# A change to a kernel

A Trainium2 kernel in raw Bass. Each change is traced through the code before it is run; then its result is given, and at the end why.

## The inputs

From the reference program:

~~~python
kernel_name = 'mk_gnn_resnorm_d2_gnn_r8_6a9ec3'
~~~

The reference program's inputs, by name, type and shape:

~~~text
x: float32 [6250, 128]
src: int32 [100000]
dst: int32 [100000]
edge_attr_2: float32 [100000, 2]
edge_attr_8: float32 [100000, 8]
L0_gnn_Wq: float32 [128, 128]
L0_gnn_bq: float32 [128]
L0_gnn_Wk: float32 [128, 128]
L0_gnn_bk: float32 [128]
L0_gnn_Wv: float32 [128, 128]
L0_gnn_bv: float32 [128]
L0_gnn_Wo: float32 [128, 128]
L0_gnn_bo: float32 [128]
L1_gnn_eW1: float32 [258, 128]
L1_gnn_eb1: float32 [128]
L1_gnn_eW2: float32 [128, 128]
L1_gnn_eb2: float32 [128]
L1_gnn_nW1: float32 [256, 128]
L1_gnn_nb1: float32 [128]
L1_gnn_nW2: float32 [128, 128]
L1_gnn_nb2: float32 [128]
~~~

## The kernel

This version passes the check below. Parts that the changes do not touch are left out, as marked.

~~~python
from contextlib import ExitStack
import concourse.bass as bass
from concourse import mybir
ALU = mybir.AluOpType
ACT = mybir.ActivationFunctionType
AX_X = mybir.AxisListType.X
F32 = mybir.dt.float32
BF16 = mybir.dt.bfloat16
I32 = mybir.dt.int32
P = 128
N = 6250
E = 100000
# ... lines 13 to 15 left out
NW = -(-N // P)
NP = NW * P
LAST = N - (NW - 1) * P
ET = 784
LASTE = E - (P - 1) * ET
G = 4
NT = -(-(E // P + NW) // (2 * G)) * 2 * G
SLOTS = NT * P
PAIRS = NT // (2 * G)
R = 16
C_ATTR, C_DST, C_SL, C_ID = 8, 10, 11, 12
WC = NW + 1
NOSLOT = float(1 << 27)
CHUNKS = P // H
CT = NT // CHUNKS
LINE = CT * P
ACC = 4
AROWS = NP + P
ZC = 10
BIG = float(2 ** 100)
EPS = 1e-5
MARK = 1.1
# ... lines 38 to 43 stand in the diff
    return [stack.enter_context(nc.semaphore(n)) for n in names.split()]
class Epoch(ExitStack):
    def __init__(self):
        super().__init__()
# ... lines 48 to 52 left out
def wait_count(eng, sem, count):
    if not isinstance(count, int) or count > 0:
        eng.wait_ge(sem, count)
def constants(c):
    nc, k = c.nc, c.stack
    sb = lambda n, s, d: k.enter_context(nc.sbuf_tensor(n, s, d))
# ... lines 59 to 64 left out
    c.win = {"src": sb("win_src", [1, NT], I32)}
# ... lines 66 to 70 left out
    (s_set, s_lane) = semaphores(nc, c.sems, "const_set lane_number")
    with ExitStack() as t:
        ii = t.enter_context(nc.sbuf_tensor("iota_int", [P, P], I32))
        li = t.enter_context(nc.sbuf_tensor("lane_int", [P, 1], I32))
# ... lines 75 to 108 left out
def load_edges(c, a, e):
    nc = c.nc
    s_def, s_ids, s_win, s_lane = semaphores(nc, c.sems, "defaults_set ids_in window_of lane_of")
    c.s_rfill, c.s_azero = semaphores(nc, c.stack, "records_filled sums_zeroed")
    s_zero, s_rcopy = semaphores(nc, c.sems, "fill_zeroed record_parts")
    e.s_in, e.s_tail = semaphores(nc, c.stack, "edges_in tails_set")
    tail = slice(P - 32, P)
    with nc.Block() as block:
        @block.gpsimd
        def _(pool):
            pool.memset(e.ids["src"][tail, LASTE:ET], NW * P).then_inc(s_def, 1)
            pool.memset(e.ids["dst"][tail, LASTE:ET], 0).then_inc(s_def, 1)
            pool.memset(e.attr[tail, LASTE * 2:ET * 2], 0.0).then_inc(e.s_tail, 1)
# ... lines 122 to 165 left out
def each_pair(eng, step, lead=0, lag=0):
    for i in range(-lead, 2):
        for b in range(2):
            step(i, b)
    with eng.Fori(2, IT // 2 - 2) as i:
        for b in range(2):
            step(i, b)
    for i in range(IT // 2 - 2, IT // 2 + lag):
        for b in range(2):
            step(i, b)
# ... lines 176 to 179 left out
def count_nodes(c, e):
    nc = c.nc
    s_win, s_lane, s_mm, s_step, s_turn, s_past, s_row, s_cnt, s_pre = semaphores(
        nc, c.sems, "count_windows count_lanes counted base_step ends_turned tile_past tile_windows "
        "node_counts nodes_before")
    s_z, s_f, s_io, s_rec = semaphores(nc, c.sems, "zero_set float_masks tile_iota record_attrs")
    with ExitStack() as t:
        sb = lambda n, s, d: t.enter_context(nc.sbuf_tensor(n, s, d))
# ... lines 188 to 207 left out
        with nc.Block() as block:
# ... lines 209 to 214 left out
            def _(pool):
                pool.memset(zero[:, :], 0.0).then_inc(s_z, 1)
                pool.memset(endc[:, :], 1e9).then_inc(s_z, 1)
# ... lines 218 to 220 left out
                pool.memset(e.start[:, NW:WC], NOSLOT).then_inc(s_z, 1)
            @block.scalar
            def _(act):
                act.activation(onef[:, :], c.ones[:, :], ACT.Copy).then_inc(s_f, 1)
                act.activation(trif[:, :], c.tri[:, :], ACT.Copy).then_inc(s_f, 1)
                act.wait_ge(e.s_in, 64)
                act.activation(e.rec[:, :, 0:H], e.mask[:, :].rearrange("p (t h) -> p t h", h=H), ACT.Copy).then_inc(s_rec, 1)
                act.activation(e.rec[:, :, C_ATTR:C_ATTR + 2], e.attr[:, :].rearrange("p (t h) -> p t h", h=2),
                               ACT.Copy).then_inc(s_rec, 1)
            @block.vector
            def _(dve):
# ... lines 232 to 242 left out
                dve.wait_ge(s_mm, IT + 1)
                dve.tensor_copy(hist[:, :], ps_c[:, 0:NW]).then_inc(s_cnt, 1)
                dve.wait_ge(s_pre, 1)
                step(dve.tensor_scalar(cnti[:, :], ps_n[:, 0:NW], float(P - 1), None, ALU.add))
# ... lines 247 to 250 left out
                step(dve.tensor_scalar(base[:, :], til[:, :], float(P), None, ALU.mult))
                dve.tensor_tensor(e.start[:, 0:NW], ps_n[:, 256:256 + NW], base[:, :], ALU.add)
                dve.wait_ge(s_turn, 1)
                dve.wait_ge(s_z, 3)
# ... lines 255 to 257 left out
                for j in range(2):
                    dve.wait_ge(s_row, j + 1)
                    dve.tensor_scalar(c.win["src"][0:1, j * HT:(j + 1) * HT], ps_w[j][0:1, 0:HT], float(NW - 1), None,
                                      ALU.min)
            @block.tensor
            def _(pe):
                pe.wait_ge(s_z, 1)
                pe.wait_ge(s_f, 2)
# ... lines 266 to 274 left out
                each_pair(pe, count)
# ... lines 276 to 280 left out
                pe.transpose(ps_e[0:NW, 0:P], ends[:, :], c.ident[:, :]).then_inc(s_turn, 1)
                for j in range(2):
                    pe.wait_ge(s_past, 1)
                    pe.matmul(ps_w[j][:, 0:HT], c.ones[:, :], past[:, j * HT:(j + 1) * HT],
                              start=True, stop=True).then_inc(s_row, 1)
# ... lines 286 to 295 stand in the diff
    with ExitStack() as t:
        sb = lambda n, s, d: t.enter_context(nc.sbuf_tensor(n, s, d))
        ohl = sb("place_oh", [P, 2, P, PG], BF16)
        ohw = sb("place_ohw", [P, 2, PG, WC], BF16)
# ... lines 300 to 304 left out
        slot = sb("slot", [P, PG], F32)
        sloti = sb("sloti", [P, PG], I32)
        tile = sb("slot_tile_16", [P, PG], I32)
        mul = sb("slot_mul", [P, PG], I32)
# ... lines 309 to 316 stand in the diff
        bk = sb("b_qkv_rows", [P, 3 * F], BF16)
        xt = sb("xt", [P, P], F32)
        kt = sb("k_rows", [P, F], F32)
        pst = t.enter_context(nc.psum_tensor("ps_place_t", [P, PG * P], BF16))
# ... lines 321 to 325 left out
        with nc.Block() as block:
            @block.sync
            def _(sp):
                for j, (m, v) in enumerate((("WqT", "bq"), ("WkT", "bk"), ("WvT", "bv"))):
                    sp.dma_start(w[:, j * F:(j + 1) * F], a[m]).then_inc(s_w, 16)
                    sp.dma_start(bias[:, j * F:(j + 1) * F], row_vector(a[v], F)).then_inc(s_w, 16)
                def load(win, cols=P):
                    wait_count(sp, s_mm, win)
                    sp.dma_start(xt[:, 0:cols], a["xT"][:, bass.ds(win * P, cols)]).then_inc(s_x, 16)
                def store(win):
                    sp.wait_ge(s_k, win + 1)
                    sp.dma_start(c.k_dram[bass.ds(win * P, P), :], kt[:, :]).then_inc(s_kout, 16)
# ... lines 338 to 351 left out
            def _(dve):
# ... lines 353 to 383 left out
                def finish(i, b):
# ... lines 385 to 388 left out
                    ahead, half, there = pair_at(i, b, 2)
                    if there:
                        windows(ahead, half)
                    dve.tensor_reduce(slot[:, :], own[:, :, :], AX_X, ALU.add).then_inc(s_red, 1)
                    dve.wait_ge(s_red, g + 1)
                    dve.tensor_copy(sloti[:, :], slot[:, :]).then_inc(s_int, 1)
# ... lines 395 to 399 left out
                    dve.scalar_tensor_tensor(out=lane[:, :], in0=tile[:, :], scalar=-float(P // CHUNKS), in1=slot[:, :],
                                             op0=ALU.mult, op1=ALU.add).then_inc(s_lane, 1)
                    dve.wait_ge(s_mul, g + 1)
                    dve.tensor_scalar(chunk[:, :], mul[:, :], 20, None, ALU.arith_shift_right).then_inc(s_chunk, 1)
                    dve.wait_ge(s_lane, g + 1)
                    dve.scalar_tensor_tensor(out=line[:, :], in0=lane[:, :], scalar=float(NT), in1=tile[:, :],
# ... lines 406 to 413 stand in the diff
                        at, half, there = pair_at(i, b, by)
                        if there:
                            work(at, half)
                    if isinstance(i, int) and i == -1:
# ... lines 418 to 420 left out
                def bias_rows_of_qkv():
                    dve.wait_ge(s_w, 96)
# ... lines 423 to 437 left out
                each_pair(dve, step, lead=1)
            @block.scalar
            def _(act):
                def turned(i, b):
                    g = 2 * i + b
                    act.wait_ge(s_tr, g + 1)
                    wait_count(act, s_slots, g - 1)
                    act.activation(lt[:, b].rearrange("p k n -> p (k n)"), pst[:, :], ACT.Copy).then_inc(s_lt, 1)
                def window(win):
                    act.wait_ge(s_mm, win + 1)
                    cols = bass.ds(win * F, F)
# ... lines 449 to 451 left out
                    act.activation(kt[:, :], psx[:, F:2 * F], ACT.Copy).then_inc(s_k, 1)
                def step(i, b):
                    if b == 0 and (not isinstance(i, int) or 0 <= i < NW):
                        window(i)
                    later, half, there = pair_at(i, b, 2)
# ... lines 457 to 460 left out
            def _(pe):
                def project(win):
                    pe.wait_ge(s_w, 96)
# ... lines 464 to 466 left out
                    wait_count(pe, s_k, win)
                    pe.matmul(psx[:, 0:3 * F], c.ones[:, :], bk[:, :], start=True, stop=False)
                    pe.matmul(psx[:, 0:3 * F], xt[:, :], w[:, :], start=False, stop=True).then_inc(s_mm, 1)
                def turn(i, b):
# ... lines 471 to 475 left out
                    ins.then_inc(s_tr, 1)
# ... lines 477 to 503 left out
                def step(i, b):
                    here = pair_at(i, b, 0)[2]
                    ahead, half, any_ahead = pair_at(i, b, 1)
                    later, later_half, any_later = pair_at(i, b, 2)
                    if any_ahead:
                        count(ahead, half)
                        gram(ahead, half)
# ... lines 511 to 513 left out
                        project(i)
                    if any_later:
                        turn(later, later_half)
                each_pair(pe, step, lead=1)
# ... lines 518 to 542 stand in the diff
def each_group(eng, step, lead=0, lag=0, groups=NG, rings=1):
    for g in range(-lead, rings * RING):
        step(g, g % RING)
    with eng.Fori(rings, groups // RING - 1) as i:
        for r in range(RING):
            step(RING * i + r, r)
    for g in range(groups - RING, groups + lag):
        step(g, g % RING)
def group_at(g, r, by, groups=NG):
    there = not isinstance(g, int) or 0 <= g + by < groups
    return g + by, (r + by) % RING, there
def ring_count(g, r, each):
    return (g - r + RING) * (each // RING)
def load_windows(eng, c, regs, side, g, n=1):
    eng.reg_load(regs[:n * G], c.win[side][0:1, bass.ds(g * G, n * G)])
    return [eng.snap(r, min_val=0, max_val=NW - 1) for r in regs[:n * G]]
def lane_onehot(dve, c, t0, n, out):
    return dve.tensor_tensor(out, c.iotab[:, :, 0:n], c.lane[:, bass.ds(t0, n)].unsqueeze(1).to_broadcast([P, P, n]),
                             ALU.is_equal)
# ... lines 562 to 568 stand in the diff
        with nc.Block() as block:
            @block.sync
            def _(sp):
                for j in range(LB):
                    t0, n = j * P, min(P, NT - j * P)
                    sp.dma_start(c.rec[:, t0:t0 + n, :].rearrange("p t r -> p (t r)"),
                                 c.rec_dram[:, t0 * R:(t0 + n) * R]).then_inc(s_r[j], 16)
                for j in range(LB):
                    t0, n = j * P, min(P, NT - j * P)
                    sp.wait_ge(s_row, j + 1)
                    sp.dma_start(c.lanes_dram[t0:t0 + n, :], rows[0:n, j, :]).then_inc(s_out, 16)
                sp.wait_ge(s_out, 16 * LB)
            @block.vector
            def _(dve):
                for j in range(LB):
# ... lines 584 to 589 stand in the diff
                    t0, n = j * P, min(P, NT - j * P)
                    pe.wait_ge(s_l, j + 1)
                    wait_count(pe, s_row, j - 1)
                    pe.transpose(ps[j % 2][0:n, 0:P], c.lane[:, t0:t0 + n], c.identb[:, :]).then_inc(s_t, 1)
            @block.scalar
            def _(act):
                for j in range(LB):
                    n = min(P, NT - j * P)
                    act.wait_ge(s_t, j + 1)
                    act.activation(rows[0:n, j, :], ps[j % 2][0:n, 0:P], ACT.Copy).then_inc(s_row, 1)
def lanes_of(c, t0, n):
    flat = c.lanes_dram.rearrange("t n -> (t n)")
# ... lines 602 to 610 stand in the diff
    s_turn, s_init = semaphores(nc, c.sems, "sc_gather_turn sc_init")
    s_fid, s_new, s_pen, s_own, s_trail, s_lead = semaphores(
        nc, c.sems, "sc_first_id sc_new_node sc_penalty sc_first_only sc_trailing sc_leading")
    SG = 2 * G
    GH = SG * H
    NS = NT // SG
    with ExitStack() as t:
# ... lines 618 to 624 stand in the diff
        block_sc = sb("sc_block", [P, 2, P], F32)
        block_id = sb("sc_block_ids", [P, 2, P], F32)
        new = sb("sc_new", [P, P], F32)
        own = sb("sc_own", [P, P], F32)
# ... lines 629 to 631 left out
        with nc.Block() as block:
            @block.sync
            def _(sp):
                def lanes(g, r):
                    wait_count(sp, s_oht, g - 1)
                    sp.dma_start(lane_rows[:, r % 2, :], lanes_of(c, g * SG, SG)).then_inc(s_lr[r % 2], 16)
                each_group(sp, lanes, rings=2, groups=NS)
            @block.gpsimd
            def _(pool):
# ... lines 641 to 664 stand in the diff
                def one_hots(g, r):
                    dve.wait_ge(s_lr[r % 2], (g - r) * 8 + 16 * (r // 2 + 1))
                    wait_count(dve, s_q, g - 1)
                    dve.tensor_scalar(oht[:, r % 2].rearrange("p k n -> p (k n)"), lane_rows[:, r % 2, :], c.pid[:, 0:1],
                                      None, ALU.is_equal).then_inc(s_oht, 1)
                def ids(g, r):
                    if r % 2 == 0:
                        wait_count(dve, s_idt, g - 2)
                        dve.tensor_copy(block_id[:, r // 2].rearrange("p (c h) -> p c h", h=H),
                                        c.rec[:, bass.ds(g * SG, CHUNKS), C_ID].unsqueeze(2).to_broadcast([P, CHUNKS, H])
                                        ).then_inc(s_ids, 2)
                flat = dot[:, :, :].rearrange("p k h -> p (k h)")
                def product(g, r):
                    dve.wait_ge(s_q, g + 1)
                    dve.wait_ge(s_k[r], ring_count(g, r, 16 * SG))
                    dve.tensor_tensor(prod[:, :], psq[r % 2][:, :], kg[:, r, :], ALU.mult).then_inc(s_prod, 1)
                def dots(g, r):
                    dve.wait_ge(s_prod, g + 1)
                    dve.tensor_reduce(flat, prod[:, :].rearrange("p (j d) -> p j d", d=D), AX_X,
                                      ALU.add).then_inc(s_dot, 1)
                def add_mask(g, r):
                    dve.wait_ge(s_dot, g + 1)
                    if r % 2 == 0:
                        wait_count(dve, s_line, g - 2)
                    dve.tensor_tensor(block_sc[:, r // 2, r % 2 * GH:(r % 2 + 1) * GH].rearrange("p (k h) -> p k h", h=H),
                                      dot[:, :, :], c.rec[:, bass.ds(g * SG, SG), 0:H], ALU.add).then_inc(s_sc, 1)
                def breaks(g, r):
                    if r % 2 == 0:
                        return
                    dve.wait_ge(s_idk, g + 1)
# ... lines 695 to 697 left out
                    cols = bass.ds((g - 1) * GH, P)
# ... lines 699 to 705 left out
                    dve.wait_ge(s_kept, g + 1)
# ... lines 707 to 713 left out
                    dve.tensor_reduce(c.lead[:, bass.ds(g - 1, 1)], own[:, :], AX_X, ALU.max).then_inc(s_lead, 2)
                def step(g, r):
                    for by, work in ((0, product), (2, one_hots), (0, dots), (0, ids), (-2, breaks),
                                     (0, add_mask)):
                        at, slot, there = group_at(g, r, by, NS)
# ... lines 719 to 722 left out
            def _(act):
                def lines(g, r):
                    if r % 2 == 0:
                        return
                    act.wait_ge(s_line, g + 1)
                    act.activation(c.sc[:, bass.ds((g - 1) * GH, P)], psl[:, 0:P], ACT.Copy).then_inc(s_kept, 2)
                    act.wait_ge(s_idt, g + 1)
                    wait_count(act, s_steps, g - 1)
                    if not (isinstance(g, int) and g == 1):
                        act.activation(c.idt[:, 0:1], c.idt[:, P:P + 1], ACT.Copy).then_inc(s_shift, 2)
                        act.wait_ge(s_shift, g - 1)
                    act.activation(c.idt[:, 1:P + 1], psi[:, 0:P], ACT.Copy).then_inc(s_idk, 2)
                each_group(act, lines, rings=2, groups=NS)
            @block.tensor
            def _(pe):
                def queries(g, r):
                    b = r % 2
                    win = load_windows(pe, c, c.pe_regs, "src", 2 * g, 2)
                    pe.wait_ge(s_oht, g + 1)
                    wait_count(pe, s_prod, g - 1)
# ... lines 743 to 755 left out
                def step(g, r):
                    for by, work in ((1, queries), (-1, lines)):
                        at, slot, there = group_at(g, r, by, NS)
# ... lines 759 to 761 left out
def softmax(c):
    nc = c.nc
    names = ("sm_step sm_masks sm_cols sm_shifted sm_heads sm_spread sm_less sm_exp sm_sum")
    (s_step, s_mask, s_col, s_shift, s_head, s_spread, s_less, s_exp, s_sum) = semaphores(
        nc, c.sems, names)
    QUARTERS = 4
    QL = LINE // QUARTERS
    with ExitStack() as t:
        sb = lambda n, s, d: t.enter_context(nc.sbuf_tensor(n, s, d))
# ... lines 771 to 783 left out
        lead = sb("sm_lead", [P, 1], F32)
# ... lines 785 to 790 left out
        with nc.Block() as block:
            @block.vector
            def _(dve):
# ... lines 794 to 844 left out
                back, after = top[:, ::-1], pen[:, 1:LINE + 1][:, ::-1]
# ... lines 846 to 885 left out
def weigh(c):
# ... lines 887 to 889 left out
    (s_oh, s_tr, s_oht, s_v, s_dst, s_away, s_row, s_same, s_con, s_mrg, s_first, s_pick, s_idx, s_out) = semaphores(
        nc, c.sems, names)
    s_sent = semaphores(nc, c.stack, "we_sent0 we_sent1 we_sent2 we_sent3")
    s_turn, s_added, s_pad = semaphores(nc, c.sems, "we_scatter_turn we_sum_free we_padded")
    s_inv, s_weight, s_first_turned, s_kept = semaphores(
# ... lines 895 to 898 left out
    with ExitStack() as t:
        sb = lambda n, s, d: t.enter_context(nc.sbuf_tensor(n, s, d))
# ... lines 901 to 908 left out
        idx = sb("we_idx", [P, RING, G], I32)
# ... lines 910 to 917 left out
        with nc.Block() as block:
# ... lines 919 to 933 left out
            def _(dve):
# ... lines 935 to 945 left out
                def front(g, r):
                    wait_count(dve, s_tr, g - 1)
                    rec = c.rec[:, bass.ds(g * G, G), :]
# ... lines 949 to 978 left out
                def index(g, r):
                    b = r % 2
                    dve.wait_ge(s_pick, g + 1)
                    for k in range(G):
                        wait_count(dve, s_sent[k], 16 * (g - RING + 1))
                    dve.tensor_scalar(idx[:, r, :], pick[:, b, :], c.trash[:, 0:1], None, ALU.add).then_inc(s_idx, 1)
                def step(g, r):
                    for by, work in ((-2, test), (-1, alike), (-2, choose), (2, front), (-2, index), (-1, weighed),
                                     (3, divide), (4, inverse)):
                        at, slot, there = group_at(g, r, by)
# ... lines 989 to 994 left out
            def _(act):
# ... lines 996 to 1010 left out
                def step(g, r):
                    for by, work in ((0, turned), (-2, leave)):
                        at, slot, there = group_at(g, r, by)
# ... lines 1014 to 1019 left out
            def _(pe):
# ... lines 1021 to 1060 left out
                def step(g, r):
                    for by, work in ((1, turn), (0, values), (-1, merge), (0, rows_of)):
                        at, slot, there = group_at(g, r, by)
# ... lines 1064 to 1069 left out
def each_batch(eng, step, lead=0, lag=0):
# ... lines 1071 to 1083 left out
    for by, work in works:
# ... lines 1085 to 1093 left out
def middle(c, a):
# ... lines 1095 to 1098 left out
     s_ab, s_b, s_part, s_rest) = semaphores(nc, c.sems, names)
# ... lines 1100 to 1107 left out
    with ExitStack() as t:
        sb = lambda n, s, d: t.enter_context(nc.sbuf_tensor(n, s, d))
# ... lines 1110 to 1145 left out
        with nc.Block() as block:
# ... lines 1147 to 1187 left out
            def _(dve):
# ... lines 1189 to 1248 left out
                def attribute(i):
                    def work(g, b, m):
# ... lines 1251 to 1299 left out
            def _(act):
# ... lines 1301 to 1311 left out
                def destination_half(g, b, m):
                    wait_count(act, s_bo[b], 16 * (g // 2))
                    act.activation(bt[:, b, 0:m, :].rearrange("p w f -> p (w f)"), psb[b][:, 0:m * F],
                                   ACT.Copy).then_inc(s_b, 1)
                def later_part(j):
                    def work(g, b, m):
# ... lines 1318 to 1320 left out
                def sums_in(g, b, m):
                    act.wait_ge(s_tr, g + 1)
                    wait_count(act, s_o, g - 1)
# ... lines 1324 to 1331 left out
            def _(pe):
                def turn(g, b, m):
                    pe.wait_ge(s_sum, 3 * g + 3)
# ... lines 1335 to 1337 left out
                    ins.then_inc(s_tr, 1)
                def project(g, b, m):
                    if g == 0:
                        pe.wait_ge(s_w, 48)
# ... lines 1342 to 1349 left out
                    ins.then_inc(s_o, 1)
# ... lines 1351 to 1356 left out
                def halves(g, b, m):
                    pe.wait_ge(s_x1t, g + 1)
                    wait_count(pe, s_rest, 2 * (g - 2) + 1)
                    wait_count(pe, s_b, g - 1)
                    for k in range(m):
                        x = c.x1t[:, (g * BW + k) * P:(g * BW + k + 1) * P]
                        pe.matmul(psa[b][:, k * F:(k + 1) * F], x, w1[:, 0:F], start=True, stop=True)
                        ins = pe.matmul(psb[b][:, k * F:(k + 1) * F], x, w1[:, F:2 * F], start=True, stop=True)
                    ins.then_inc(s_ab, 1)
                for step in range(-2, BATCHES + 1):
# ... lines 1367 to 1375 stand in the diff
    s_turn, s_ones = semaphores(nc, c.sems, "ed_gather_turn ed_ones_set")
    K = 9 * 2 * G
    GP = G * P
    with ExitStack() as t:
        sb = lambda n, s, d: t.enter_context(nc.sbuf_tensor(n, s, d))
        parts, wc = c.attr_parts, c.attr_weights
        w2 = sb("w_2", [P, F], F32)
        b2 = sb("b_2", [P, F], F32)
# ... lines 1384 to 1393 stand in the diff
        ef = sb("ed_efs", [P, 2, G, F], F32)
        pst = t.enter_context(nc.psum_tensor("ps_ed_oht", [P, 1024], BF16))
        psz = [t.enter_context(nc.psum_tensor(f"ps_z{b}", [P, 512], F32)) for b in range(2)]
        pso = [t.enter_context(nc.psum_tensor(f"ps_ed_o{b}", [P, 512], F32)) for b in range(2)]
        pss = [t.enter_context(nc.psum_tensor(f"ps_ed_s{b}", [P, 512], F32)) for b in range(2)]
        with nc.Block() as block:
            @block.sync
            def _(sp):
                sp.dma_start(w2[:, :], a["eW2"]).then_inc(s_w, 16)
                sp.dma_start(b2[:, :], row_vector(a["eb2"], F)).then_inc(s_w, 16)
                def lanes(g, r):
                    if r % 2 == 0:
                        wait_count(sp, s_oht, g - 2)
                        sp.dma_start(lane_rows[:, r // 2, :], lanes_of(c, g * G, 2 * G)).then_inc(s_lr[r // 2], 16)
                each_group(sp, lanes, rings=2)
            @block.gpsimd
            def _(pool):
# ... lines 1411 to 1430 stand in the diff
                    dve.tensor_scalar(oht[:, r].rearrange("p k n -> p (k n)"),
                                      lane_rows[:, r // 2, r % 2 * GP:(r % 2 + 1) * GP], c.pid[:, 0:1], None,
                                      ALU.is_equal).then_inc(s_oht, 1)
                    wait_count(dve, s_tr, g - RING + 1)
                    dve.tensor_copy(attr[:, r, 0:K].rearrange("p (j x) -> p j x", j=3),
                                    parts[:, bass.ds(g * 6 * G, 6 * G)].unsqueeze(1).to_broadcast([P, 3, 6 * G])
                                    ).then_inc(s_at, 1)
                def by_edges(g, r):
                    wait_count(dve, s_sum, g - RING + 1)
                    dve.tensor_tensor(ohf[:, r], c.iota[:, :].unsqueeze(1).to_broadcast([P, G, P]),
                                      c.lane[:, bass.ds(g * G, G)].unsqueeze(2).to_broadcast([P, G, P]),
                                      ALU.is_equal).then_inc(s_ohf, 1)
                def back(g, r):
                    win = load_windows(dve, c, c.dve_regs, "src", g)
                    dve.wait_ge(s_sum, g + 1)
                    for k in range(G):
                        dve.wait_ge(s_add, G * g + k + 1)
# ... lines 1448 to 1454 stand in the diff
                dve.memset(c.vals[:, :], 0.0).then_inc(s_add, 1)
                dve.wait_ge(s_pad, 1)
                dve.wait_ge(s_w, 32)
# ... lines 1458 to 1466 left out
                dve.tensor_scalar(b2k[:, :], b2p[:, 0, :], c.ident[:, 0:1], None, ALU.mult).then_inc(s_bias, 1)
                for j in (1, 2):
                    n += 1
# ... lines 1470 to 1476 stand in the diff
                    act.wait_ge(s_tr, g + 1)
                    wait_count(act, s_z, g - 1)
                    act.activation(att[:, r % 2, :], pst[:, 0:P], ACT.Copy).then_inc(s_att, 1)
                def hidden(g, r):
                    act.wait_ge(s_z, g + 1)
                    wait_count(act, s_o, g - 1)
                    act.activation(ht[:, r % 2, :], psz[r % 2][:, :], ACT.Silu).then_inc(s_h, 1)
                def feature(g, r):
                    act.wait_ge(s_o, g + 1)
                    wait_count(act, s_sum, g - 1)
                    act.activation(ef[:, r % 2].rearrange("p k f -> p (k f)"), pso[r % 2][:, :],
                                   ACT.Silu).then_inc(s_f, 1)
                def step(g, r):
                    for by, work in ((1, turned), (0, hidden), (-1, feature)):
                        at, slot, there = group_at(g, r, by)
                        if there:
                            work(at, slot)
                each_group(act, step, lead=1, lag=1, rings=2)
            @block.tensor
            def _(pe):
                pe.wait_ge(s_w, 32)
                pe.wait_ge(s_bias, 8)
                def turn(g, r):
                    pe.wait_ge(s_at, g + 1)
                    wait_count(pe, s_att, g)
                    pe.transpose(pst[:, 0:P], attr[:, r, :], c.identb[:, :]).then_inc(s_tr, 1)
                def inputs(g, r):
                    b = r % 2
                    win = load_windows(pe, c, c.pe_regs, "src", g)
                    pe.wait_ge(s_att, g + 1)
                    pe.wait_ge(s_oht, g + 1)
                    wait_count(pe, s_h, g - 1)
                    for k in range(G):
                        z = psz[b][:, k * P:(k + 1) * P]
                        pe.matmul(z, wc[:, k, :], att[:, b, :], start=True, stop=False)
                        for j in range(3):
                            pe.matmul(z, c.tab[:, j, bass.ds(win[k] * F, F)], oht[:, r, k, :], start=False, stop=False)
                        if k == 0:
                            pe.wait_ge(s_b[r], ring_count(g, r, 16 * G))
                        ins = pe.matmul(z, bg[:, r, k * F:(k + 1) * F], c.ident[:, :], start=False, stop=True,
                                        is_transpose=True)
                    ins.then_inc(s_z, 1)
                def second(g, r):
                    b = r % 2
                    pe.wait_ge(s_h, g + 1)
                    wait_count(pe, s_f, g - 1)
# ... lines 1523 to 1527 left out
                    ins.then_inc(s_o, 1)
                def sums(g, r):
                    b = r % 2
                    pe.wait_ge(s_f, g + 1)
                    pe.wait_ge(s_ohf, g + 1)
# ... lines 1533 to 1536 left out
                    ins.then_inc(s_sum, 1)
                def step(g, r):
                    for by, work in ((1, turn), (0, inputs), (-2, sums), (-1, second)):
                        at, slot, there = group_at(g, r, by)
# ... lines 1541 to 1543 left out
def finale(c, a, out):
# ... lines 1545 to 1547 left out
    (s_w, s_b, s_bias, s_set, s_pre, s_hid, s_o, s_res, s_tot, s_mean, s_cen, s_sq, s_var, s_std, s_rstd, s_norm,
     s_out) = semaphores(nc, c.sems, names)
    s_x = semaphores(nc, c.sems, "fi_x_in0 fi_x_in1 fi_x_in2 fi_x_in3")
    HALF = BATCHES // 2 + 1
    with ExitStack() as t:
        sb = lambda n, s, d: t.enter_context(nc.sbuf_tensor(n, s, d))
# ... lines 1554 to 1576 left out
        with nc.Block() as block:
# ... lines 1578 to 1650 left out
            def _(dve):
# ... lines 1652 to 1668 left out
                def residual(g):
                    n, m = size(g) * F, size(g)
                    dve.wait_ge(s_x[g % 4], 16 * (g // 4 + 1))
                    dve.wait_ge(s_o, g + 1)
                    dve.tensor_tensor(c.work[:, nodes(g)], pso[g % 4][:, 0:n], xr[:, g % 4, 0:n], ALU.add).then_inc(s_res, 1)
# ... lines 1674 to 1706 left out
def clear_semaphores(c, sems):
    nc = c.nc
    with nc.Block() as block:
        @block.gpsimd
        def _(pool):
            for s in sems:
                pool.sem_clear(s)
def program(nc, a, out):
    with ExitStack() as stack:
        c = Ctx()
        c.nc, c.stack = nc, stack
# ... lines 1718 to 1721 left out
        c.rec_dram = dram("records_dram", [P, NT * R])
        c.lanes_dram = nc.dram_tensor("lanes_dram", [NT, P], BF16, kind="Internal").ap()
        c.rec_rows = c.rec_dram.rearrange("p (t r) -> (p t) r", r=R)
        c.acc_dram = [dram(f"sums_dram{n}", [AROWS, F]) for n in range(ACC)]
        c.pe_regs = [nc.tensor.alloc_register(f"pe_window{k}") for k in range(2 * G)]
        c.dve_regs = [nc.vector.alloc_register(f"dve_window{k}") for k in range(2 * G)]
        sb = lambda st, n, s, d: st.enter_context(nc.sbuf_tensor(n, s, d))
        with Epoch() as c.sems:
            constants(c)
# ... lines 1731 to 1736 stand in the diff
                with ExitStack() as st:
                    e = Ctx()
                    e.ids = {s: sb(st, "ids_" + s, [P, ET], I32) for s in SIDES}
                    e.hi = sb(st, "win_of", [P, ET], BF16)
                    e.lane = sb(st, "lane_of", [P, ET], BF16)
                    e.start = sb(st, "starts", [P, WC], F32)
                    e.rec = c.rec[:, 0:ET, :]
                    c.rfill = sb(st, "rfill", [P, RF, R], F32)
                    c.fill = sb(st, "zero_rows", [P, ZC * F], F32)
                    with ExitStack() as st2:
                        e.tmpi = sb(st2, "tmp_int", [P, ET], I32)
                        e.attr = sb(st2, "attr_in", [P, ET * 2], F32)
                        e.mask = sb(st2, "mask_in", [P, ET * H], F32)
# ... lines 1750 to 1752 left out
                with ExitStack() as st:
                    c.sc = sb(st, "scores", [P, LINE], F32)
                    with ExitStack() as st2:
# ... lines 1756 to 1759 left out
                        c.lead = sb(st2, "leading_maxima", [P, NT // (2 * G)], F32)
# ... lines 1761 to 1764 left out
            clear_semaphores(c, c.sems.taken)
        with ExitStack() as c.sems:
            c.x1t = sb(stack, "x1t", [P, NP], F32)
            c.work = sb(stack, "work", [P, NP], F32)
            c.attr_parts = c.work[:, 0:NT * 3].bitcast(BF16)
            c.attr_weights = sb(stack, "attr_weights", [P, G, F], BF16)
            middle(c, a)
            c.vals = sb(stack, "vals", [P, NP], F32)
# ... lines 1773 to 1792 left out
~~~

## The check

Each version is built for the chip and then run in the instruction-level simulator with its race detector on. The run must end, and the outputs must be finite and agree with the reference within bounds. A version can fail by a data race, a semaphore race, a deadlock, NaN or inf, wrong values, a read of memory that it has not written, or a refusal by the build. The simulator fills memory that was never written with NaN and refuses most reads of bytes that still belong to an earlier tile. The race detector takes semaphore waits and drains, with what follows from them, as order. Queue order serves between TensorE's matmuls and transposes, except in the row-tile case below; on another engine it does not order a compute instruction's write after an earlier compute instruction's read, whatever the distance. It also counts as data races, when nothing orders them, two engines on one PSUM bank and 32-partition quadrant, reads included; two matmuls from different row tiles of one tiling mode into one bank and quadrant; and two Pool instructions in which different Q7 cores both read or both write the same 16 partitions, the cores being counted from each operand's start partition. A wait on an engine's compute instruction covers its earlier compute instructions. Most reads of SBUF or PSUM bytes last written under another tensor's name are refused, padding included.

## Change 1, to the kernel above

~~~diff
--- before.py
+++ after.py
@@ -38,6 +38,7 @@
 PG = 8
 IT = ET // PG
 RF = NT // 16
+AHEAD = 4
 class Ctx:
     pass
 def semaphores(nc, stack, names):
@@ -286,10 +287,10 @@
 def place_and_project(c, e, a):
     nc = c.nc
     names = ("place_onehot_n place_onehot_w place_turned place_onehot_t place_gram place_earlier place_table_kept "
-             "place_counted place_slots masked slot slot_int slot_tile slot_scaled slot_lane slot_chunk slot_line row_index rec_slot")
+             "place_counted place_slots masked slot slot_int slot_tile slot_scaled slot_lane slot_chunk slot_line row_index")
     (s_ohl, s_ohw, s_tr, s_lt, s_gram, s_gm, s_tab, s_hist, s_slots, s_msk, s_red, s_int, s_tile, s_mul, s_lane, s_chunk,
-     s_line, s_idx, s_rec) = semaphores(nc, c.sems, names)
-    s_sent = semaphores(nc, c.stack, "records_sent0 records_sent1")
+     s_line, s_idx) = semaphores(nc, c.sems, names)
+    s_sent = semaphores(nc, c.stack, " ".join(f"records_sent{n}" for n in range(AHEAD)))
     (s_turn,) = semaphores(nc, c.sems, "scatter_turn")
     (s_x, s_kout, s_w, s_bias, s_parts, s_mm, s_qv, s_k) = semaphores(
         nc, c.sems, "x_in k_out w_in qkv_bias place_parts qkv_ready qv_read k_read")
@@ -309,8 +310,7 @@
         chunk = sb("slot_chunk_i", [P, PG], I32)
         lane = sb("slot_lane_f", [P, PG], F32)
         line = sb("slot_line_f", [P, PG], F32)
-        idx = sb("row_idx", [P, 2, PG], I32)
-        out = sb("rec_out", [P, 2, PG, R], F32)
+        idx = sb("row_idx", [P, ET], I32)
         w = sb("w_qkv", [P, 3 * F], F32)
         bias = sb("b_qkv", [P, 3 * F], F32)
         bp = sb("b_qkv_parts", [P, 3, 3 * F], BF16)
@@ -406,8 +406,7 @@
                                              op0=ALU.mult, op1=ALU.add).then_inc(s_line, 1)
                     dve.wait_ge(s_chunk, g + 1)
                     dve.wait_ge(s_line, g + 1)
-                    wait_count(dve, s_sent[b], 16 * PG * i)
-                    dve.scalar_tensor_tensor(out=idx[:, b, :], in0=chunk[:, :], scalar=-float(NT - 1), in1=line[:, :],
+                    dve.scalar_tensor_tensor(out=idx[:, bass.ds(g * PG, PG)], in0=chunk[:, :], scalar=-float(NT - 1), in1=line[:, :],
                                              op0=ALU.mult, op1=ALU.add).then_inc(s_idx, 1)
                 def step(i, b):
                     for by, work in ((2, nodes), (1, keep), (1, earlier), (0, finish)):
@@ -518,25 +517,16 @@
             @block.gpsimd
             def _(pool):
                 pool.wait_ge(c.s_rfill, 16 * (NT // RF))
-                def record(g, b, j):
-                    pool.tensor_copy(out[:, b, j, :], e.rec[:, bass.ds(g * PG + j, 1), :].rearrange("p t r -> p (t r)")
-                                     ).then_inc(s_rec, 1)
-                def send(i, b):
-                    g = 2 * i + b
-                    wait_count(pool, s_sent[b], 16 * PG * i)
-                    record(g, b, 0)
+                for g in range(IT):
                     pool.wait_ge(s_idx, g + 1)
-                    for j in range(PG):
-                        if j + 1 < PG:
-                            record(g, b, j + 1)
-                        pool.wait_ge(s_rec, PG * g + j + 1)
-                        pool.sem_inc(s_turn, 1)
+                    wait_count(pool, s_sent[g % AHEAD], 16 * PG * (g // AHEAD))
+                    pool.sem_inc(s_turn, 1)
+                    for t in range(g * PG, (g + 1) * PG):
                         pool.indirect_dma_start(
-                            c.rec_rows, bass.IndirectOffsetOnAxis(ap=idx[:, b, j:j + 1], axis=0),
-                            out[:, b, j, :], None, bounds_check=SLOTS - 1, oob_is_err=False).then_inc(s_sent[b], 16)
-                each_pair(pool, send)
-                for b in range(2):
-                    pool.wait_ge(s_sent[b], 16 * PG * (IT // 2))
+                            c.rec_rows, bass.IndirectOffsetOnAxis(ap=idx[:, t:t + 1], axis=0),
+                            e.rec[:, t, :], None, bounds_check=SLOTS - 1, oob_is_err=False).then_inc(s_sent[g % AHEAD], 16)
+                for n in range(AHEAD):
+                    pool.wait_ge(s_sent[n], 16 * PG * len(range(n, IT, AHEAD)))
 NG = NT // G
 LB = -(-NT // P)
 RING = 4
@@ -562,7 +552,7 @@
 def load_records(c):
     nc = c.nc
     s_r = semaphores(nc, c.sems, " ".join(f"records_in{j}" for j in range(LB)))
-    s_l, s_t, s_row, s_out = semaphores(nc, c.sems, "lanes_taken lanes_turned lane_rows lanes_out")
+    s_l, s_t, s_row, s_out, s_di = semaphores(nc, c.sems, "lanes_taken lanes_turned lane_rows lanes_out dst_index")
     with ExitStack() as t:
         rows = t.enter_context(nc.sbuf_tensor("lane_rows", [P, LB, P], BF16))
         ps = [t.enter_context(nc.psum_tensor(f"ps_lanes{b}", [P, 1024], BF16)) for b in range(2)]
@@ -584,6 +574,7 @@
                     t0, n = j * P, min(P, NT - j * P)
                     dve.wait_ge(s_r[j], 16)
                     dve.tensor_copy(c.lane[:, t0:t0 + n], c.rec[:, t0:t0 + n, C_SL]).then_inc(s_l, 1)
+                    dve.tensor_copy(c.didx[:, t0:t0 + n], c.rec[:, t0:t0 + n, C_DST]).then_inc(s_di, 1)
             @block.tensor
             def _(pe):
                 for j in range(LB):
@@ -602,9 +593,9 @@
     return row_vector(flat[bass.ds(t0 * P, n * P)], n * P)
 def score(c):
     nc = c.nc
-    names = ("sc_onehot_t sc_q sc_index sc_prod sc_dot sc_score sc_line sc_kept sc_ids sc_ids_t "
+    names = ("sc_onehot_t sc_q sc_prod sc_dot sc_score sc_line sc_kept sc_ids sc_ids_t "
              "sc_ids_kept sc_ids_shift sc_steps")
-    (s_oht, s_q, s_idx, s_prod, s_dot, s_sc, s_line, s_kept, s_ids, s_idt, s_idk, s_shift,
+    (s_oht, s_q, s_prod, s_dot, s_sc, s_line, s_kept, s_ids, s_idt, s_idk, s_shift,
      s_steps) = semaphores(nc, c.sems, names)
     s_lr = semaphores(nc, c.sems, "sc_lanes_in0 sc_lanes_in1")
     s_k = semaphores(nc, c.stack, "sc_k_in0 sc_k_in1 sc_k_in2 sc_k_in3")
@@ -618,7 +609,6 @@
         sb = lambda n, s, d: t.enter_context(nc.sbuf_tensor(n, s, d))
         lane_rows = sb("sc_lane_rows", [P, 2, SG * P], BF16)
         oht = sb("sc_oht", [P, 2, SG, P], F32)
-        idx = sb("sc_idx", [P, RING, SG, R], I32)
         kg = sb("sc_k", [P, RING, SG * F], F32)
         prod = sb("sc_prods", [P, SG * F], F32)
         dot = sb("sc_dots", [P, SG, H], F32)
@@ -641,24 +631,15 @@
                 pool.memset(c.idt[:, 0:1], -5.0).then_inc(s_init, 1)
                 pool.memset(c.lead[:, :], -BIG).then_inc(s_init, 1)
                 pool.memset(c.trail[:, :, :], -BIG).then_inc(s_init, 1)
-                def index(g, r, k):
-                    if k == 0:
-                        wait_count(pool, s_k[r], (g - r) * (16 * SG // RING))
-                    pool.tensor_copy(idx[:, r, k, :], c.rec[:, bass.ds(g * SG + k, 1), :].rearrange("p t r -> p (t r)")
-                                     ).then_inc(s_idx, 1)
-                def gather(g, r):
+                for g in range(NS):
+                    r = g % RING
                     wait_count(pool, s_prod, g - RING + 1)
+                    pool.sem_inc(s_turn, 1)
                     for k in range(SG):
-                        ahead, slot, there = (g, r, True) if k + 1 < SG else group_at(g, r, 1, NS)
-                        if there:
-                            index(ahead, slot, (k + 1) % SG)
-                        pool.wait_ge(s_idx, SG * g + k + 1)
-                        pool.sem_inc(s_turn, 1)
+                        t = g * SG + k
                         pool.indirect_dma_start(kg[:, r, k * F:(k + 1) * F], None, c.k_dram[:, :],
-                                                bass.IndirectOffsetOnAxis(ap=idx[:, r, k, C_DST:C_DST + 1], axis=0)
+                                                bass.IndirectOffsetOnAxis(ap=c.didx[:, t:t + 1], axis=0)
                                                 ).then_inc(s_k[r], 16)
-                index(0, 0, 0)
-                each_group(pool, gather, groups=NS)
             @block.vector
             def _(dve):
                 dve.wait_ge(s_init, 3)
@@ -1367,9 +1348,9 @@
                     works(step, (1, project), (-1, halves), (2, turn), (0, turn_rows))
 def edges(c, a):
     nc = c.nc
-    names = ("ed_weights ed_padded ed_onehot_f ed_turned ed_attr_t ed_onehot_t ed_index ed_attr ed_z ed_h "
+    names = ("ed_weights ed_padded ed_onehot_f ed_turned ed_attr_t ed_onehot_t ed_attr ed_z ed_h "
              "ed_o ed_f ed_sums ed_added ed_bias")
-    (s_w, s_pad, s_ohf, s_tr, s_att, s_oht, s_idx, s_at, s_z, s_h, s_o, s_f, s_sum,
+    (s_w, s_pad, s_ohf, s_tr, s_att, s_oht, s_at, s_z, s_h, s_o, s_f, s_sum,
      s_add, s_bias) = semaphores(nc, c.sems, names)
     s_lr = semaphores(nc, c.sems, "ed_lanes_in0 ed_lanes_in1")
     s_b = semaphores(nc, c.stack, "ed_b_in0 ed_b_in1 ed_b_in2 ed_b_in3")
@@ -1384,10 +1365,9 @@
         b2p = sb("b_2_parts", [P, 3, F], BF16)
         b2k = sb("b_2_rows", [P, F], BF16)
         lane_rows = sb("ed_lane_rows", [P, 2, 2 * GP], BF16)
-        ohf = sb("ed_ohf", [P, RING, G, P], F32)
+        ohf = c.rec[:, 0:RING * G * P // R, :].rearrange("p t r -> p (t r)").rearrange("p (b k n) -> p b k n", b=RING, k=G)
         oht = sb("ed_oht", [P, RING, G, P], BF16)
         att = sb("ed_attr_t", [P, 2, P], BF16)
-        idx = sb("ed_idx", [P, RING, G], I32)
         bg = sb("ed_bg", [P, RING, G * F], F32)
         attr = sb("ed_attrs", [P, RING, P], BF16)
         ht = sb("ed_hts", [P, 2, GP], F32)
@@ -1411,20 +1391,17 @@
                 pool.memset(attr[:, :, :], 0.0).then_inc(s_ones, 1)
                 pool.wait_ge(s_ones, 1)
                 pool.memset(attr[:, :, K:K + 3], 1.0).then_inc(s_pad, 1)
-                def gather(g, r):
-                    pool.wait_ge(s_idx, g + 1)
+                for g in range(NG):
+                    r = g % RING
                     wait_count(pool, s_z, g - RING + 1)
                     pool.sem_inc(s_turn, 1)
                     for k in range(G):
+                        t = g * G + k
                         pool.indirect_dma_start(bg[:, r, k * F:(k + 1) * F], None, c.b_dram[:, :],
-                                                bass.IndirectOffsetOnAxis(ap=idx[:, r, k:k + 1], axis=0)
+                                                bass.IndirectOffsetOnAxis(ap=c.didx[:, t:t + 1], axis=0)
                                                 ).then_inc(s_b[r], 16)
-                each_group(pool, gather)
             @block.vector
             def _(dve):
-                def index(g, r):
-                    wait_count(dve, s_b[r], (g - r) * (16 * G // RING))
-                    dve.tensor_copy(idx[:, r, :], c.rec[:, bass.ds(g * G, G), C_DST]).then_inc(s_idx, 1)
                 def front(g, r):
                     dve.wait_ge(s_lr[r // 2], ring_count(g, r, 16))
                     wait_count(dve, s_z, g - RING + 1)
@@ -1448,7 +1425,7 @@
                         acc = c.vals[:, bass.ds(win[k] * P, P)]
                         dve.tensor_tensor(acc, acc, pss[r % 2][:, k * P:(k + 1) * P], ALU.add).then_inc(s_add, 1)
                 def step(g, r):
-                    for by, work in ((3, index), (2, front), (0, by_edges), (-3, back)):
+                    for by, work in ((2, front), (0, by_edges), (-3, back)):
                         at, slot, there = group_at(g, r, by)
                         if there:
                             work(at, slot)
@@ -1470,7 +1447,7 @@
                     dve.wait_ge(s_bias, n)
                     dve.scalar_tensor_tensor(out=b2k[:, :], in0=b2p[:, j, :], scalar=c.ident[:, j:j + 1],
                                              in1=b2k[:, :], op0=ALU.mult, op1=ALU.add).then_inc(s_bias, 1)
-                each_group(dve, step, lead=3, lag=3, rings=2)
+                each_group(dve, step, lead=2, lag=3, rings=2)
             @block.scalar
             def _(act):
                 def turned(g, r):
@@ -1731,6 +1708,7 @@
             c.tab = sb(stack, "tab", [P, 3, NP], BF16)
             c.qtab = c.tab[:, :, :].rearrange("p j n -> p (j n)")[:, 0:2 * NP].bitcast(F32)
             c.lane = sb(stack, "lanes", [P, NT], BF16)
+            c.didx = sb(stack, "dst_index", [P, NT], I32)
             c.rec = sb(stack, "records", [P, NT, R], F32)
             with ExitStack() as values:
                 c.vtab = sb(values, "value_tab", [P, NP], F32)
~~~

### Trace

**Step 1. The diff in order.**
- `AHEAD = 4` is new.
- place: `s_rec` goes, and `s_sent` becomes four semaphores.
- place: `idx` becomes `[P, ET]` I32 and `out` goes.
- place: DVE `finish` loses its `s_sent` wait and writes `idx[:, ds(g*PG, PG)]`.
- place: the Pool copies go. 98 static groups scatter straight from `e.rec[:, t, :]`.
- load_records: `s_di` is new, and DVE writes `c.didx` per block.
- score: `s_idx`, `idx` and the index copies go. Gathers use `c.didx`.
- edges: `s_idx`, `idx` and the DVE `index` go, gathers use `c.didx`, `ohf` becomes a view of `c.rec`, and lead is 2.
- program: `c.didx [P, NT]` I32 is allocated.

**Step 2. Constants.** `ET`=784, `PG`=8, so `IT`=98. `NW`=49; 781+49=830 rounds up to `NT`=832. `NG`=208, `NS`=104, `LB`=7. `NW`=49 and `Q` windows are not altered.

**Step 3. Counts of the place scatter.** Group 0 waits `s_idx >= 1` and no `s_sent`, then issues 8 DMAs, which bring 128 to `s_sent[0]`. Group 4 waits `s_sent[0] >= 128`. Group 50 waits `s_sent[2] >= 1536`: the earlier groups on that semaphore are 2..46, twelve of them, 12*128=1536. Group 97 waits `s_sent[1] >= 3072`. The last waits use `len(range(n, 98, 4))` = 25, 25, 24, 24, which sum to 98. Can a wait be met by a later group's completions? Each group starts on its semaphore only after the full count of the one before, and the eight inside a group are awaited only in total. The Trainium skill warns of two DMAs sharing a semaphore where the wait is for the first alone; no such wait exists here.

**Step 4. Index bytes.** DVE writes columns 8g..8g+7, and g=97 ends at 783. Each column is written once, so no later write needs to follow a DMA's read. DMA t reads column t after `s_idx >= g + 1`, and `then_inc(s_idx, 1)` sits on the writer. The operand is `[P,8]` against `[P,8]` inputs, and the index is `[P,1]` I32, as legal as before.

**Step 5. DVE waits lost.** The removed `s_sent` wait also held DVE back. Does the write of `line` or `chunk` at g+1 still follow the read by the idx instruction at g? Before either write comes `dve.wait_ge(s_red, g + 1)` for the new group, on a reduce issued after the old idx instruction. A wait on an engine's compute instruction covers its earlier compute instructions, so both reads are ordered. The removed wait stood after the write of `line` and never served that purpose.

**Step 6. Source of the scatter.** DMAs now read `c.rec` in place. Are the rows complete? The old Pool issued `record(g, b, 0)` before waiting `s_idx`, so the row contents came from earlier blocks. The writers of columns 10 to 12 are left out. The old copy read all 16 columns too, so written state is no worse. The shape `[P, 16]` F32 meets rows of 16 F32. The next writer of these bytes is the SP load in load_records. Pool's four final waits require every scatter to have landed before the block ends. Indices of padded edges stay dropped by `bounds_check`.

**Step 7. More scatters in flight.** At most 32 instead of 16 are open. Real slots are distinct, and two groups already overlapped freely before. The score gathers already allow four groups of eight, so descriptor load is no new peak.

**Step 8. `c.didx`.** Blocks j=0..5 write 128 columns, j=6 writes 768..831, so all 832 are written. DVE first waits `s_r[j] >= 16`. Input is a strided F32 column and output is I32, the same conversion as the removed edges index. Nothing waits on `s_di`; is the DVE write ordered before Pool's gathers in score? It depends on the block boundary. In count_nodes, DVE writes `c.win["src"]` with no increment at all, and PE loads registers from it in later blocks; the boundary likely completes and orders such writes. That orders `c.didx` as well. `s_di` lies in `c.sems` and is cleared in a later block.

**Step 9. Score gathers.** Group 0..3 start free. Group 4 waits `s_prod >= 1`: `product(0)` has waited `s_k[0] >= 128` and read `kg` slot 0. Group 103 waits `s_prod >= 100`, group 99 done, same slot 3. The index for g=103, k=7 is t=831. The dropped `s_k` wait protected only the removed `idx`.

**Step 10. Edges gathers.** Group g waits `s_z >= g-3`. PE raised it for g-4 after waiting `s_b[r]` and reading `bg` in slot r. PE waits 64, 128, ... up to 52*64=3328 for g=207. Increments of a later group on `s_b[r]` therefore follow the earlier wait. The last t is 207*4+3=831. DVE's `front` and `by_edges` keep their own `s_z`, `s_tr` and `s_sum` waits, so removing `index` uncovers no buffer.

**Step 11. Lead 2.** DVE runs -2..7, the loop covers 8..203, then 204..210. At -2, `front(0)` uses slot (2+2)%4=0. In the loop `front` reaches 205. At 205 it reaches 207, and `back` at 210 handles 207. All groups are served.

**Step 12. `ohf` in `c.rec`.** RING*G*P/R = 128 records, 2048 F32, split 4x4x128: contiguous, 8192 bytes per partition. Who else reads these bytes in edges? The only printed reader, `index`, is gone; `front` reads `c.attr_parts` in `c.work`, and lanes come from `c.lane`. Each slot is written before PE reads it (`s_ohf`), and reuse at g waits `s_sum >= g-3`. The name stays that of `c.rec`, so no foreign-name read arises. Parts of finale are left out; the printed ones do not use records. Middle reads come in an earlier block.

**Step 13. Space and semaphores.** `didx` adds 3328 bytes throughout; place adds 3136 and drops 1088; score drops 2048; edges drops 8256. Softmax, weigh and middle grow by 3328 each, and their totals cannot be formed from the printed lines. The first epoch's semaphore count rises by one net, and by one more with the persistent ones weighed apart; the printed names are below the 256 on the core, of which some are reserved.

**Step 14. Weighing.** No certain or schedule-dependent fault was found. The riskiest new access is the scatter reading `c.rec` in place, closed by the final `pool.wait_ge(s_sent[n], ...)`; next is the unawaited `c.didx` write, closed by the block boundary. Residual risk is space in unseen allocations. The forecast is a pass.

Verdict before the run: it passes the check (chance of passing: 86 in 100).

### Result

The version passed the check. It also gave the right result on a Trainium2 chip.

## Why change 1 passed

A near version failed with a semaphore race:

~~~text
SemaphoreRace: Pool (I-1825) waits for semaphore $143 records_sent0 >= 128, which can be met by Pool (I-1619) (incremented it to 16), Pool (I-1622) (incremented it to 32), Pool (I-1625) (incremented it to 48), Pool (I-1628) (incremented it to 64), Pool (I-1631) (incremented it to 80), Pool (I-1634) (incremented it to 96), Pool (I-1637) (incremented it to 112), Pool (I-1640) (incremented it to 128) and also by Pool (I-1775) (incremented it to 400), Pool (I-1778) (incremented it to 416), Pool (I-1781) (incremented it to 432), Pool (I-1784) (incremented it to 448), Pool (I-1787) (incremented it to 464), Pool (I-1790) (incremented it to 480), Pool (I-1793) (incremented it to 496), Pool (I-1796)  [cut]
~~~

From that version to this one:

~~~diff
--- before.py
+++ after.py
@@ -39,5 +39,5 @@
 IT = ET // PG
 RF = NT // 16
-AHEAD = 6
+AHEAD = 4
 class Ctx:
     pass
@@ -291,5 +291,5 @@
     (s_ohl, s_ohw, s_tr, s_lt, s_gram, s_gm, s_tab, s_hist, s_slots, s_msk, s_red, s_int, s_tile, s_mul, s_lane, s_chunk,
      s_line, s_idx) = semaphores(nc, c.sems, names)
-    s_sent = semaphores(nc, c.stack, "records_sent0 records_sent1")
+    s_sent = semaphores(nc, c.stack, " ".join(f"records_sent{n}" for n in range(AHEAD)))
     (s_turn,) = semaphores(nc, c.sems, "scatter_turn")
     (s_x, s_kout, s_w, s_bias, s_parts, s_mm, s_qv, s_k) = semaphores(
@@ -520,12 +520,12 @@
                 for g in range(IT):
                     pool.wait_ge(s_idx, g + 1)
-                    wait_count(pool, s_sent[g % 2], 16 * PG * (g // 2 - AHEAD // 2))
+                    wait_count(pool, s_sent[g % AHEAD], 16 * PG * (g // AHEAD))
                     pool.sem_inc(s_turn, 1)
                     for t in range(g * PG, (g + 1) * PG):
                         pool.indirect_dma_start(
                             c.rec_rows, bass.IndirectOffsetOnAxis(ap=idx[:, t:t + 1], axis=0),
-                            e.rec[:, t, :], None, bounds_check=SLOTS - 1, oob_is_err=False).then_inc(s_sent[g % 2], 16)
-                for b in range(2):
-                    pool.wait_ge(s_sent[b], 16 * PG * (IT // 2))
+                            e.rec[:, t, :], None, bounds_check=SLOTS - 1, oob_is_err=False).then_inc(s_sent[g % AHEAD], 16)
+                for n in range(AHEAD):
+                    pool.wait_ge(s_sent[n], 16 * PG * len(range(n, IT, AHEAD)))
 NG = NT // G
 LB = -(-NT // P)
~~~

The riskiest place is the wait that paces the record scatters: `wait_count(pool, s_sent[g % AHEAD], 16 * PG * (g // AHEAD))`. The rule behind the message is that, among DMA increments such as these, each one a wait does not count must be ordered after the wait or after the increments it counts. The DMA skill page gives the reason: DMAs in flight on one semaphore can finish parts early and fill the count.

With four semaphores, group 4 waits `records_sent0` >= 128 when only group 0 has added to it. Group 8 waits for 256, and group 4 started only after 128 was reached. No later group is open on the awaited semaphore. Group 97 waits for 3072 on the second one, the full sum of its 24 predecessors there.

The near version kept two semaphores and used `16 * PG * (g // 2 - AHEAD // 2)` with `AHEAD = 6`. Its first positive wait on `records_sent0` is at group 8, 128 * (4 - 3) = 128, when groups 0, 2, 4 and 6 may all be in flight. The message names increments to 16 up to 128 (group 0) and others beginning at 400 = 384 + 16, which are group 6's.

The index and source need no slot wait: each `idx` column is written once, and the final waits cover all 98 groups before the block ends.

The trace in hindsight. The forecast was right. Step 3 decided it: each group starts on its semaphore only after the full count before it, with 25, 25, 24 and 24 groups, sum 98.

Step 13 is false where it says the count rises "by one more with the persistent ones weighed apart". The first `c.sems` loses `s_rec` and score's `s_idx` and gains `s_di`, so minus 1. The persistent `s_sent` goes from 2 to 4, so the net is plus 1 while that epoch is open (the `s_idx` of edges goes in the second `c.sems`).

Step 6 rested on left-out writers of `c.rec`, step 8 on an inferred block boundary, step 13 on unseen space totals. The pass and the chip result settle these doubts for this version.

To carry over. When a change lets more DMA groups be in flight, check that everything already issued on that semaphore beyond a partial wait's threshold is ordered after the increments that the wait counts. If later groups that are not ordered after the counted ones may already be open on it, as with two semaphores and a lag of several groups, the count can be met by the wrong ones.
